# A change to a kernel

A Trainium2 kernel in Tile for eight cores. Each change is traced through the code before it is run; then its result is given, and at the end why.

## The inputs

From the reference program:

~~~python
kernel_name = 'mk_decoder_postln_d1_seqx_r8_79df36'
~~~

The reference program's inputs, by name, type and shape, before any split over the cores:

~~~text
x: bfloat16 [1, 1024, 128]
ctx_1024: bfloat16 [1, 6404, 128]
L0_attn_Wu: bfloat16 [128, 128]
L0_attn_bu: bfloat16 [128]
L0_attn_Wv: bfloat16 [128, 128]
L0_attn_bv: bfloat16 [128]
L0_attn_W1: bfloat16 [64, 64]
L0_attn_b1: bfloat16 [64]
L0_attn_W2: bfloat16 [64, 64]
L0_attn_b2: bfloat16 [64]
L0_attn_W3: bfloat16 [64, 128]
L0_attn_b3: bfloat16 [128]
L0_attn_Wo: bfloat16 [128, 128]
L0_attn_bo: bfloat16 [128]
L0_xattn_ln_l_w: bfloat16 [128]
L0_xattn_ln_l_b: bfloat16 [128]
L0_xattn_ln_c_w: bfloat16 [128]
L0_xattn_ln_c_b: bfloat16 [128]
L0_xattn_Wq: bfloat16 [128, 1024]
L0_xattn_Wkv: bfloat16 [128, 2048]
L0_xattn_Wo: bfloat16 [1024, 128]
L0_xattn_bo: bfloat16 [128]
L0_ffn_Wr: bfloat16 [8, 128]
L0_ffn_We: bfloat16 [8, 128, 128]
~~~

## The kernel

This version passes the check below. Parts that the changes do not touch are left out, as marked.

~~~python
import math
import ml_dtypes
import numpy as np
import concourse.bass as bass
import concourse.tile as tile
from concourse import mybir
from concourse.kernels.custom_comms.mesh import tile_mesh_einops_device
BF = mybir.dt.bfloat16
F32 = mybir.dt.float32
ACT = mybir.ActivationFunctionType
ALU = mybir.AluOpType
AX = mybir.AxisListType
ENG = mybir.EngineType
C8 = ("core_a", "core_b", "hbm")
GROUPS = [list(range(8))]
EPS = 1e-5
CAP = 385
E11 = float(np.exp(11.0))
EM11 = float(np.exp(-11.0))
RA, RB = 104, 96
def input_shard_spec():
    return {
        "L0_attn_Wu": (None, C8),
        "L0_attn_bu": (C8,),
        "L0_attn_Wv": (None, C8),
        "L0_attn_bv": (C8,),
        "L0_attn_W3": (None, C8),
        "L0_attn_b3": (C8,),
# ... lines 29 to 31 left out
def _tables():
    bf = ml_dtypes.bfloat16
    L, E = 1024, 64
    pos = np.arange(L, dtype=np.float64)[:, None]
    div = np.exp(np.arange(0, E, 2, dtype=np.float64) * -(math.log(10000.0) / E))
    pe = np.zeros((L, E))
    pe[:, 0::2] = np.sin(pos * div)
    pe[:, 1::2] = np.cos(pos * div)
    peT = pe.T.astype(np.float32)
    hi = peT.astype(bf)
    lo = (peT - hi.astype(np.float32)).astype(bf)
    pe_hl = np.concatenate([hi, lo], 0)
    th = np.pi * (2 * np.arange(128) + 1) / 256.0
    r = np.arange(128)
    t = np.arange(256)
    fwd = np.concatenate([np.cos(np.outer(r, th)), -np.sin(np.outer(r, th))], 1)
    inv = np.concatenate([np.cos(np.outer(th, t)), -np.sin(np.outer(th, t))], 1) / 128.0
    eye = np.eye(128)
    cen = eye - 1.0 / 128
    up = np.triu(np.ones((128, 128)), 1)
    sel = np.tile(np.eye(16), (8, 1))
    sel2 = np.zeros((128, 12))
    sel2[:24] = np.tile(np.eye(12), (2, 1))
    dec = np.exp(-0.01 * (np.arange(8)[None, :] * 128 + np.arange(128)[:, None])).astype(np.float32)
    ca = np.concatenate([eye, fwd], 1).astype(np.float32).astype(bf)
    cb = np.concatenate([inv, cen, up, sel, sel2], 1).astype(np.float32).astype(bf)
    return pe_hl, ca, cb, dec
def kernel(tc, ins, outs):
    nc = tc.nc
    out = outs[0]
    pe_np, ca_np, cb_np, dec_np = _tables()
    pe_d = nc.inline_tensor(pe_np, name="tab_pe")
    ca_d = nc.inline_tensor(ca_np, name="tab_ca")
    cb_d = nc.inline_tensor(cb_np, name="tab_cb")
    dec_d = nc.inline_tensor(dec_np, name="tab_dec")
    pid = nc.partition_id()
# ... lines 68 to 74 stand in the diff
        tc.psum_pool(name="psM", bufs=2) as psM,
        tc.manual_schedule(engines={ENG.PE, ENG.Activation, ENG.DVE}),
    ):
        def bank():
            return psM.tile([128, 512], F32, name="m", tag="m")
        def bankb():
            return psM.tile([128, 1024], BF, name="mb", tag="m")
        def sbank():
            return psS.tile([128, 2, 512], F32, name="S", tag="S")
        mm = nc.tensor.matmul
        V, A = nc.vector, nc.scalar
        pe = cp.tile([128, 1024], BF, name="pe")
        ca = cp.tile([128, 384], BF, name="ca")
        cb = cp.tile([128, 796], BF, name="cb")
        x_nat = cp.tile([128, 8, 128], BF, name="x_nat")
        cxa = cp.tile([RA, 4, 128], BF, name="cxa")
        cxb = cp.tile([RB, 4, 128], BF, name="cxb")
        cxt = cp.tile([4, 128], BF, name="cxt")
# ... lines 93 to 100 stand in the diff
        wkv = cp.tile([128, 2, 128], BF, name="wkv")
        wo2 = cp.tile([128, 128], BF, name="wo2")
        wr_n = cp.tile([8, 128], BF, name="wr_n")
        we = cp.tile([128, 8, 128], BF, name="we")
# ... lines 105 to 129 stand in the diff
        nc.sync.dma_start(wq[:], ins["L0_xattn_Wq"][:, :])
        nc.sync.dma_start(cxt[:], ctx[6400:6404, :])
        nc.sync.dma_start(wo2[:], ins["L0_xattn_Wo"][:, :])
        nc.gpsimd.dma_start(wr_n[:], ins["L0_ffn_Wr"][:, :])
        nc.gpsimd.dma_start(we[:], ins["L0_ffn_We"][:, :, :].rearrange("e d f -> d e f"))
        ident = ca[:, 0:128]
        fwd = ca[:, 128:384]
        inv = cb[:, 0:512]
        cen = cb[:, 512:640]
# ... lines 139 to 145 stand in the diff
        avg = cp.tile([128, 128], BF, name="avg")
        V.memset(avg[:], 1.0 / 128)
# ... lines 148 to 243 stand in the diff
            for w, src in ((0, vri), (1, vsw)):
                n = 8 - k
                t = wp.tile([128, 2, 8, 16], BF, name=f"t{w}{k}")
# ... lines 247 to 254 stand in the diff
            mm(pc, inv[:, ri * 256 : ri * 256 + 128], ys[:, ri], start=(ri == 0), stop=False, skip_group_check=True)
        for ri in range(2):
# ... lines 257 to 262 stand in the diff
            nc.tensor.transpose(pt[0:16, tb * 128 : tb * 128 + 128], yb[:, tb, :], ident)
        V.tensor_copy(ysend[:, 0:512], pt[0:16, 0:512])
        A.copy(ysend[:, 512:1024], pt[0:16, 512:1024])
        yT = cp.tile([128, 1024], BF, name="yT")
        tile_mesh_einops_device(tc, yT[:], ysend[:], repeat="R c n -> S (R c) n", replica_groups=GROUPS, stream="y")
# ... lines 268 to 274 stand in the diff
        colsb = cp.tile([128, 6], BF, name="colsb")
# ... lines 276 to 287 stand in the diff
        mm(pcol[:, 9:10], cen, colsb[:, 0:1], start=True, stop=True, skip_group_check=True)
        mm(pcol[:, 10:11], cen, colsb[:, 5:6], start=True, stop=True, skip_group_check=True)
        bcol = cp.tile([128, 8], F32, name="bcol")
# ... lines 291 to 300 stand in the diff
        def kv_mm(ci, pk, pvv):
            src, c, base = chunks[ci]
            flat = src[:].rearrange("p r s -> p (r s)")
            n = min(512, flat.shape[1] - c)
            mm(pk[:, 0:n], wkvf[:, 0, :], flat[:, c : c + n], start=True, stop=True)
            for i in range(n // 128):
                mm(pvv[:, i * 128 : i * 128 + 128], flat[:, c + i * 128 : c + i * 128 + 128], wkvf[:, 1, :], start=True, stop=True, skip_group_check=True)
            return base + c, n
        def kev(eng, o, n, pk):
            if eng is A:
                A.activation(kT[:, o : o + n], pk[:, 0:n], ACT.Identity, bias=b_k)
            else:
# ... lines 313 to 324 stand in the diff
            mm(dst, cen, xT[:, sl], start=True, stop=False)
            mm(dst, wo1[:], yT[:, sl], start=False, stop=False)
# ... lines 327 to 333 stand in the diff
        mm(pvar, avg[:], sq[:], start=True, stop=True)
        l2 = ep.tile([128, 256], F32, name="l2")
        A.activation(l2[:], pvar, ACT.Ln, bias=epsb[:, 1:2], scale=1.0 + EPS)
# ... lines 337 to 423 stand in the diff
                ps = bank()
                for w in range(2):
# ... lines 426 to 494 stand in the diff
                ts = slice(i * 128, i * 128 + 128)
                mm(lgp[:, 8 * i : 8 * i + 8], zh[:, ts], wrT[:], start=(i == 0), stop=False, skip_group_check=True)
                mm(lgp[:, 8 * i : 8 * i + 8], zl[:, ts], wrT[:], start=False, stop=True, skip_group_check=True)
# ... lines 498 to 557 stand in the diff
            nc.sync.dma_start(out[0, qs, :].rearrange("(a p) f -> p a f", p=128), ob[:])
        def qk(i):
            p, b = divmod(i, 25)
            S = psS.tile([128, 2, 2, NQ], F32, name="S", tag="S")
            for j in range(2):
                s0 = (b * 2 + j) * 128
                for c in range(2):
                    for h in range(2):
                        hs = slice(64 * h, 64 * h + 64)
                        mm(S[64 * c : 64 * c + 64, h, j, :], kT[hs, s0 + 64 * c : s0 + 64 * c + 64], qT[hs, p * NQ : p * NQ + NQ], start=True, stop=True, skip_group_check=True)
            return S
        ods = {0: None}
        def av(i):
            p, b = divmod(i, 25)
            if b == 0:
                ods[p] = psO.tile([128, 2, 2, NQ], F32, name="od")
            od, P = ods[p], Ps.pop(i)
            for j in range(2):
                s = b * 2 + j
                for oi in range(2):
                    for rh in range(2):
                        rs_ = slice(64 * rh, 64 * rh + 64)
                        for h in range(2):
                            w = vS[rs_, s, 64 * h : 64 * h + 64] if oi == 0 else ones[rs_, 0:64]
                            mm(od[64 * h : 64 * h + 64, rh, oi, :], w, P[rs_, h, j, :], start=(s == 0 and oi == 0), stop=(s == 49 and rh == 1), skip_group_check=True)
            if b == 24:
                ts = slice(32 * p, 32 * p + 4)
                for oi in range(2):
                    for h in range(2):
                        w = vT[ts, 64 * h : 64 * h + 64] if oi == 0 else ones[ts, 0:64]
                        mm(od[64 * h : 64 * h + 64, 0, oi, :], w, Pt[ts, h, :], start=False, stop=True, skip_group_check=True)
        def evac(p):
            od = ods[p]
            o1 = ep.tile([128, 2, NQ], F32, name="o1")
            V.tensor_copy(o1[:], od[:, 1])
# ... lines 593 to 604 stand in the diff
            V.tensor_scalar(P[:], P[:], E11, EM11, op0=ALU.min, op1=ALU.max)
# ... lines 606 to 636 stand in the diff
~~~

## The check

Each version is built for the chip and then run in the instruction-level simulator with its race detector on. The run must end, and the outputs must be finite and agree with the reference within bounds. A version can fail by a data race, a semaphore race, a deadlock, NaN or inf, wrong values, a read of memory that it has not written, or a refusal by the build. The simulator fills memory that was never written with NaN and refuses most reads of bytes that still belong to an earlier tile. Tile gives a tile its slot at its first write; tiles of one tag take their slots in the order in which the code first writes them, while other ready work may be reordered; a deadlock over slots is found when the kernel is built.

## Change 1, to the kernel above

~~~diff
--- before.py
+++ after.py
@@ -68,7 +68,7 @@
     with (
         tc.sbuf_pool(name="const", bufs=1) as cp,
         tc.sbuf_pool(name="work", bufs=1) as wp,
-        tc.sbuf_pool(name="ptile", bufs=5) as pp,
+        tc.sbuf_pool(name="ptile", bufs=7) as pp,
         tc.sbuf_pool(name="ep", bufs=2) as ep,
         tc.psum_pool(name="psS", bufs=2) as psS,
         tc.psum_pool(name="psO", bufs=1) as psO,
@@ -93,8 +93,9 @@
         w1 = cp.tile([128, 64], BF, name="w1")
         w2 = cp.tile([128, 64], BF, name="w2")
         w3 = cp.tile([128, 16], BF, name="w3")
+        b12 = cp.tile([128, 2], BF, name="b12")
         wuv = cp.tile([128, 32], BF, name="wuv")
-        row = cp.tile([1, 176 + 768], BF, name="row")
+        row = cp.tile([1, 48 + 768], BF, name="row")
         dec = cp.tile([128, 8], F32, name="dec")
         wo1 = cp.tile([128, 128], BF, name="wo1")
         wq = cp.tile([128, 128], BF, name="wq")
@@ -105,25 +106,27 @@
         ctx = ins["ctx_1024"][0]
         def rowload(eng, a, n, name):
             eng.dma_start(row[0:1, a : a + n], ins[name][:].unsqueeze(0))
-        nc.scalar.dma_start(pe[:], pe_d[:, :])
-        nc.sync.dma_start(ca[:], ca_d[:, :])
+        def dup(eng, dst, name, n):
+            eng.dma_start(dst, ins[name][:, :].unsqueeze(0).to_broadcast([2, 64, n]))
+        nc.sync.dma_start(cxa[:], ctx[bass.ds(pid * 800, 4 * RA), :].rearrange("(p j) d -> p j d", j=4))
+        dup(nc.scalar, w1[:], "L0_attn_W1", 64)
+        nc.sync.dma_start(pe[:], pe_d[:, :])
+        nc.scalar.dma_start(ca[:], ca_d[:, :])
         nc.sync.dma_start(x_nat[:], ins["x"][0].rearrange("(p a) d -> p a d", a=8))
-        nc.scalar.dma_start(w1[:], ins["L0_attn_W1"][:, :].unsqueeze(0).to_broadcast([2, 64, 64]))
-        rowload(nc.scalar, 0, 64, "L0_attn_b1")
-        nc.sync.dma_start(cxa[:], ctx[bass.ds(pid * 800, 4 * RA), :].rearrange("(p j) d -> p j d", j=4))
-        nc.scalar.dma_start(w2[:], ins["L0_attn_W2"][:, :].unsqueeze(0).to_broadcast([2, 64, 64]))
-        rowload(nc.gpsimd, 64, 64, "L0_attn_b2")
-        nc.scalar.dma_start(w3[:], ins["L0_attn_W3"][:, :].unsqueeze(0).to_broadcast([2, 64, 16]))
-        rowload(nc.gpsimd, 128, 16, "L0_attn_bu")
-        rowload(nc.gpsimd, 144, 16, "L0_attn_bv")
-        rowload(nc.gpsimd, 160, 16, "L0_attn_b3")
+        nc.scalar.dma_start(b12[:, 0:1], ins["L0_attn_b1"][:].unsqueeze(1).unsqueeze(0).to_broadcast([2, 64, 1]))
+        dup(nc.scalar, w2[:], "L0_attn_W2", 64)
+        nc.gpsimd.dma_start(b12[:, 1:2], ins["L0_attn_b2"][:].unsqueeze(1).unsqueeze(0).to_broadcast([2, 64, 1]))
+        rowload(nc.gpsimd, 0, 16, "L0_attn_bu")
+        rowload(nc.gpsimd, 16, 16, "L0_attn_bv")
+        rowload(nc.gpsimd, 32, 16, "L0_attn_b3")
         nc.sync.dma_start(wuv[:, 0:16], ins["L0_attn_Wu"][:, :])
         nc.sync.dma_start(wuv[:, 16:32], ins["L0_attn_Wv"][:, :])
+        dup(nc.sync, w3[:], "L0_attn_W3", 16)
         nc.gpsimd.dma_start(dec[:], dec_d[:, :])
+        nc.sync.dma_start(cxb[:], ctx[bass.ds(pid * 800 + 4 * RA, 4 * RB), :].rearrange("(p j) d -> p j d", j=4))
         nc.sync.dma_start(cb[:], cb_d[:, :])
-        nc.sync.dma_start(cxb[:], ctx[bass.ds(pid * 800 + 4 * RA, 4 * RB), :].rearrange("(p j) d -> p j d", j=4))
         for i, n in enumerate(["L0_attn_bo", "L0_xattn_ln_l_w", "L0_xattn_ln_l_b", "L0_xattn_ln_c_w", "L0_xattn_ln_c_b", "L0_xattn_bo"]):
-            rowload(nc.gpsimd, 176 + 128 * i, 128, n)
+            rowload(nc.gpsimd, 48 + 128 * i, 128, n)
         wkv_v = ins["L0_xattn_Wkv"][:, :].rearrange("d (g n) -> d g n", g=2)
         nc.sync.dma_start(wkv[:], wkv_v[:, :, bass.ds(pid * 128, 128)])
         nc.sync.dma_start(wo1[:], ins["L0_attn_Wo"][:, :])
@@ -139,7 +142,8 @@
         upm = cb[:, 640:768]
         sel = cb[:, 768:784]
         sel2 = cb[0:24, 784:796]
-        ones = cp.tile([128, 512], BF, name="ones")
+        A.preload_act_table_set("gelu_apprx_tanh_and_others")
+        ones = cp.tile([128, 128], BF, name="ones")
         V.memset(ones[:], 1.0)
         w3z = cp.tile([128, 2, 16], BF, name="w3z")
         V.memset(w3z[:], 0.0)
@@ -148,96 +152,101 @@
         epsb = cp.tile([128, 2], F32, name="epsb")
         V.memset(epsb[:, 0:1], EPS)
         V.memset(epsb[:, 1:2], EPS * EPS)
-        mhalf = cp.tile([128, 4], F32, name="mhalf")
+        mhalf = cp.tile([128, 16], F32, name="mhalf")
         V.memset(mhalf[:], -0.5)
+        econ = cp.tile([128, 2], F32, name="econ")
+        V.memset(econ[:], float(np.e))
         kTz = cp.tile([128, 4, 2, 128], BF, name="kTz")
-        V.memset(kTz[:], 0.0)
-        A.preload_act_table_set("gelu_apprx_tanh_and_others")
+        nc.gpsimd.memset(kTz[:], 0.0)
+        def cstat1(cx, mv, j, R):
+            st = ep.tile([R, 6], F32, name="bst")
+            V.bn_stats(st[:], cx[:, j, :])
+            V.bn_aggr(mv[:, j, :], st[:])
+        def prsqrt(o, i, R, n):
+            nc.gpsimd.tensor_scalar(o, i, EPS, None, op0=ALU.add)
+            nc.gpsimd.tensor_tensor(o, o, mhalf[0:R, 0:n], op=ALU.pow)
+        def crstd(mv, R, nm):
+            rs = wp.tile([R, 4], F32, name=f"crs{nm}")
+            prsqrt(rs[:], mv[:, :, 1], R, 4)
+            nm_ = wp.tile([R, 4], F32, name=f"cnm{nm}")
+            nc.gpsimd.tensor_tensor(nm_[:], mv[:, :, 0], rs[:], op=ALU.mult)
+            nc.gpsimd.tensor_scalar(nm_[:], nm_[:], -1.0, None, op0=ALU.mult)
+            return rs, nm_
+        def cnorm(cx, R, st, nm):
+            rs, nm_ = st
+            cn = wp.tile([R, 4, 128], BF, name=f"cn{nm}")
+            for j in range(4):
+                A.activation(cn[:, j, :], cx[:, j, :], ACT.Identity, bias=nm_[:, j : j + 1], scale=rs[:, j : j + 1])
+            return cn
+        cAa = cp.tile([128, 8, 4 * RA], BF, name="cAa")
+        cAb = cp.tile([128, 8, 4 * RB], BF, name="cAb")
+        cTa = cp.tile([128, 4 * RA], BF, name="cTa")
+        cTb = cp.tile([128, 4 * RB], BF, name="cTb")
+        def ctransp(cn, R, cT):
+            ps = bankb()
+            for j in range(4):
+                nc.tensor.transpose(ps[:, j * R : j * R + R], cn[:, j, :], ca[0:R, 0:R])
+            A.copy(cT[:], ps[:, 0 : 4 * R])
+        mva = wp.tile([RA, 4, 2], F32, name="mva")
+        mvb = wp.tile([RB, 4, 2], F32, name="mvb")
+        for j in range(4):
+            cstat1(cxa, mva, j, RA)
+        sta = crstd(mva, RA, "a")
+        b12f = cp.tile([128, 2], F32, name="b12f")
+        V.tensor_copy(b12f[:, 0:1], b12[:, 0:1])
         sc1 = sbank()
         for hf in range(2):
             hs = slice(64 * hf, 64 * hf + 64)
-            mm(sc1[hs, 0, :], w1[:], pe[:, hf * 512 : hf * 512 + 512], start=True, stop=False, skip_group_check=True)
+            mm(sc1[hs, 0, :], w1[:], pe[:, hf * 512 : hf * 512 + 512], start=True, stop=True, skip_group_check=True)
+        h1 = wp.tile([128, 512], BF, name="h1")
+        A.activation(h1[:], sc1[:, 0, :], ACT.Gelu_apprx_tanh, bias=b12f[:, 0:1])
+        xT = cp.tile([128, 1024], BF, name="xT")
+        xTv = xT[:].rearrange("d (p a) -> d a p", a=8)
+        px = [bankb(), bankb()]
+        pxv = [t[:, 0:512].rearrange("d (a p) -> d a p", a=4) for t in px]
+        for i in range(4):
+            nc.tensor.transpose(pxv[0][:, i, :], x_nat[:, i, :], ident)
+        V.tensor_copy(xTv[:, 0:4, :], pxv[0])
+        V.tensor_copy(b12f[:, 1:2], b12[:, 1:2])
         for hf in range(2):
             hs = slice(64 * hf, 64 * hf + 64)
-            mm(sc1[hs, 0, :], row[0:1, 0:64], ones[0:1, :], start=False, stop=True, skip_group_check=True)
-        h1 = wp.tile([128, 512], BF, name="h1")
-        A.activation(h1[:], sc1[:, 0, :], ACT.Gelu_apprx_tanh)
-        xT = cp.tile([128, 1024], BF, name="xT")
-        xTv = xT[:].rearrange("d (p a) -> d a p", a=8)
-        px = bankb()
-        for i in range(8):
-            nc.tensor.transpose(px[:, i * 128 : i * 128 + 128], x_nat[:, i, :], ident)
-        pxv = px[:].rearrange("d (a p) -> d a p", a=8)
-        V.tensor_copy(xTv[:, 0:4, :], pxv[:, 0:4, :])
-        A.copy(xTv[:, 4:8, :], pxv[:, 4:8, :])
-        def cstats(cx, R, nm):
-            mv = wp.tile([R, 4, 2], F32, name=f"mv{nm}")
-            for j in range(4):
-                st = ep.tile([R, 6], F32, name="bst")
-                V.bn_stats(st[:], cx[:, j, :])
-                V.bn_aggr(mv[:, j, :], st[:])
-            rs = wp.tile([R, 4], F32, name=f"crs{nm}")
-            nc.gpsimd.tensor_scalar(rs[:], mv[:, :, 1], EPS, None, op0=ALU.add)
-            nc.gpsimd.tensor_tensor(rs[:], rs[:], mhalf[0:R, :], op=ALU.pow)
-            return mv, rs
-        def cnorm(cx, R, mv, rs, nm):
-            cn = wp.tile([R, 4, 128], BF, name=f"cn{nm}")
-            for j in range(4):
-                V.tensor_scalar(cn[:, j, :], cx[:, j, :], mv[:, j, 0:1], rs[:, j : j + 1], op0=ALU.subtract, op1=ALU.mult)
-            return cn
-        mva, rsa = cstats(cxa, RA, "a")
-        for hf in range(2):
-            hs = slice(64 * hf, 64 * hf + 64)
-            mm(sc1[hs, 1, :], w2[hs, :], h1[hs, :], start=True, stop=False, skip_group_check=True)
-        for hf in range(2):
-            hs = slice(64 * hf, 64 * hf + 64)
-            mm(sc1[hs, 1, :], row[0:1, 64:128], ones[0:1, :], start=False, stop=True, skip_group_check=True)
+            mm(sc1[hs, 1, :], w2[hs, :], h1[hs, :], start=True, stop=True, skip_group_check=True)
         h2 = wp.tile([128, 512], BF, name="h2")
-        A.activation(h2[:], sc1[:, 1, :], ACT.Gelu_apprx_tanh)
-        A.preload_act_table_set("natural_log_exp_and_others")
+        for i in range(4, 8):
+            nc.tensor.transpose(pxv[1][:, i - 4, :], x_nat[:, i, :], ident)
+        V.tensor_copy(xTv[:, 4:8, :], pxv[1])
+        A.activation(h2[:], sc1[:, 1, :], ACT.Gelu_apprx_tanh, bias=b12f[:, 1:2])
         for hf in range(2):
             V.tensor_copy(w3z[64 * hf : 64 * hf + 64, hf, :], w3[64 * hf : 64 * hf + 64, :])
         sc2 = sbank()
         pu = sc2[:, 0, 0:256].rearrange("p (a c) -> p a c", a=8)
-        mm(pu, ones[0:1, 0:128], row[0:1, 128:160].unsqueeze(1).to_broadcast([1, 8, 32]), start=True, stop=False, skip_group_check=True)
+        ph = sc2[:, 0, 256:384].rearrange("p (a c) -> p a c", a=8)
+        mm(pu, ones[0:1, :], row[0:1, 0:32].unsqueeze(1).to_broadcast([1, 8, 32]), start=True, stop=False, skip_group_check=True)
+        mm(ph, ones[0:1, :], row[0:1, 32:48].unsqueeze(1).to_broadcast([1, 8, 16]), start=False, stop=False, skip_group_check=True)
         for tb in range(8):
             mm(pu[:, tb, :], xT[:, tb * 128 : tb * 128 + 128], wuv[:], start=False, stop=True, skip_group_check=True)
+        for tb in range(8):
+            mm(ph[:, tb, :], h2[:, (tb % 4) * 128 : (tb % 4) * 128 + 128], w3z[:, tb // 4, :], start=False, stop=True, skip_group_check=True)
         vb = wp.tile([128, 8, 16], BF, name="vb")
         V.tensor_copy(vb[:], pu[:, :, 16:32])
+        hd = wp.tile([128, 8, 16], BF, name="hd")
+        V.tensor_tensor(hd[:], ph, dec[:].unsqueeze(2).to_broadcast([128, 8, 16]), op=ALU.mult)
         ub = wp.tile([128, 8, 16], F32, name="ub")
+        A.copy(ub[:], pu[:, :, 0:16])
         def spectrum(bk, src):
             pv = bk.rearrange("p (b a c) -> p b a c", b=2, a=8)
             for ri in range(2):
                 mm(pv[:, ri], fwd[:, ri * 128 : ri * 128 + 128], src, start=True, stop=True, skip_group_check=True)
             return pv
         pv = spectrum(sc2[:, 1, 0:256], vb[:])
-        ph = sc2[:, 0, 256:384].rearrange("p (a c) -> p a c", a=8)
-        mm(ph, ones[0:1, 0:128], row[0:1, 160:176].unsqueeze(1).to_broadcast([1, 8, 16]), start=False, stop=False, skip_group_check=True)
-        for tb in range(8):
-            mm(ph[:, tb, :], h2[:, (tb % 4) * 128 : (tb % 4) * 128 + 128], w3z[:, tb // 4, :], start=False, stop=True, skip_group_check=True)
         vri = wp.tile([128, 2, 8, 16], BF, name="vri")
         vsw = wp.tile([128, 2, 8, 16], BF, name="vsw")
         V.tensor_copy(vri[:], pv)
+        pv = spectrum(sc2[:, 1, 256:512], hd[:])
+        hri = wp.tile([128, 2, 8, 16], BF, name="hri")
+        A.copy(hri[:], pv)
         V.tensor_scalar(vsw[:, 0], vri[:, 1], -1.0, None, op0=ALU.mult)
         V.tensor_copy(vsw[:, 1], vri[:, 0])
-        cna = cnorm(cxa, RA, mva, rsa, "a")
-        hd = wp.tile([128, 8, 16], BF, name="hd")
-        V.tensor_tensor(hd[:], ph, dec[:].unsqueeze(2).to_broadcast([128, 8, 16]), op=ALU.mult)
-        cAa = cp.tile([128, 8, 4 * RA], BF, name="cAa")
-        cAb = cp.tile([128, 8, 4 * RB], BF, name="cAb")
-        cTa = cp.tile([128, 4 * RA], BF, name="cTa")
-        cTb = cp.tile([128, 4 * RB], BF, name="cTb")
-        def ctransp(cn, R, cT, eng):
-            ps = bankb()
-            for j in range(4):
-                nc.tensor.transpose(ps[:, j * R : j * R + R], cn[:, j, :], ca[0:R, 0:R])
-            eng(cT[:], ps[:, 0 : 4 * R])
-        ctransp(cna, RA, cTa, A.copy)
-        tile_mesh_einops_device(tc, cAa[:], cTa[:], repeat="R p s -> S p R s", replica_groups=GROUPS, stream="c")
-        pv = spectrum(sc2[:, 1, 256:512], hd[:])
-        hri = wp.tile([128, 2, 8, 16], BF, name="hri")
-        V.tensor_copy(hri[:], pv)
-        A.copy(ub[:], pu[:, :, 0:16])
         py = bank()
         pyv = py[:, 0:256].rearrange("p (b a c) -> p b a c", b=2, a=8)
         for k in range(8):
@@ -247,8 +256,14 @@
                 hb = hri[:, w, k, :].unsqueeze(1).unsqueeze(1).to_broadcast([128, 2, n, 16])
                 V.tensor_tensor(t[:, :, 0:n, :], src[:, :, 0:n, :], hb, op=ALU.mult)
                 mm(pyv[:, :, k:8, :], ident, t[:, :, 0:n, :], start=(k == 0 and w == 0), stop=(k == 7 and w == 1), skip_group_check=True)
+        cna = cnorm(cxa, RA, sta, "a")
+        ctransp(cna, RA, cTa)
+        tile_mesh_einops_device(tc, cAa[:], cTa[:], repeat="R p s -> S p R s", replica_groups=GROUPS, stream="c")
+        A.preload_act_table_set("natural_log_exp_and_others")
         ys = wp.tile([128, 2, 8, 16], BF, name="ys")
         V.tensor_copy(ys[:], pyv)
+        cstat1(cxb, mvb, 0, RB)
+        cstat1(cxb, mvb, 1, RB)
         ps = bank()
         pc = ps[:, 0:128].rearrange("p (a c) -> p a c", a=8)
         for ri in range(2):
@@ -257,6 +272,9 @@
             mm(pc[:, 1:8, :], inv[:, ri * 256 + 128 : ri * 256 + 256], ys[:, ri, 0:7, :], start=False, stop=(ri == 1), skip_group_check=True)
         yb = wp.tile([128, 8, 16], BF, name="yb")
         V.tensor_tensor(yb[:], pc, ub[:], op=ALU.mult)
+        cstat1(cxb, mvb, 2, RB)
+        cstat1(cxb, mvb, 3, RB)
+        stb = crstd(mvb, RB, "b")
         ysend = wp.tile([16, 1024], BF, name="ysend")
         pt = bankb()
         for tb in range(8):
@@ -268,7 +286,7 @@
         sc3 = sbank()
         pcol = sc3[:, 0, 0:16]
         for i in range(6):
-            mm(pcol[:, i : i + 1], row[0:1, 176 + 128 * i : 304 + 128 * i], ones[0:1, 0:1], start=True, stop=True, skip_group_check=True)
+            mm(pcol[:, i : i + 1], row[0:1, 48 + 128 * i : 176 + 128 * i], ones[0:1, 0:1], start=True, stop=True, skip_group_check=True)
         cols = cp.tile([128, 6], F32, name="cols")
         V.tensor_copy(cols[:], pcol[:, 0:6])
         c_lw, c_cw = cols[:, 1:2], cols[:, 3:4]
@@ -276,12 +294,6 @@
         V.tensor_copy(colsb[:], pcol[:, 0:6])
         wkvf = cp.tile([128, 2, 128], BF, name="wkvf")
         V.tensor_scalar(wkvf[:], wkv[:], c_cw, None, op0=ALU.mult)
-        wqf = cp.tile([128, 128], BF, name="wqf")
-        V.tensor_scalar(wqf[:], wq[:], c_lw, 0.125, op0=ALU.mult, op1=ALU.mult)
-        wm = wp.tile([128, 1], F32, name="wm")
-        V.tensor_reduce(wm[:], wo1[:], axis=AX.X, op=ALU.add)
-        wmn = wp.tile([128, 128], BF, name="wmn")
-        V.tensor_scalar(wmn[:], avg[:], wm[:], -1.0, op0=ALU.mult, op1=ALU.mult)
         mm(pcol[:, 6:7], wq[:], colsb[:, 2:3], start=True, stop=True, skip_group_check=True)
         mm(pcol[:, 7:8], wkv[:, 0, :], colsb[:, 4:5], start=True, stop=True, skip_group_check=True)
         mm(pcol[:, 8:9], wkv[:, 1, :], colsb[:, 4:5], start=True, stop=True, skip_group_check=True)
@@ -291,10 +303,12 @@
         V.tensor_copy(bcol[:, 0:5], pcol[:, 6:11])
         V.tensor_scalar(bcol[:, 0:1], bcol[:, 0:1], 0.125, None, op0=ALU.mult)
         b_q, b_k, b_v, b_o1, b_o2, b_po = [bcol[:, i : i + 1] for i in range(6)]
-        mvb, rsb = cstats(cxb, RB, "b")
-        cnb = cnorm(cxb, RB, mvb, rsb, "b")
-        ctransp(cnb, RB, cTb, V.tensor_copy)
-        tile_mesh_einops_device(tc, cAb[:], cTb[:], repeat="R p s -> S p R s", replica_groups=GROUPS, stream="c")
+        wqf = cp.tile([128, 128], BF, name="wqf")
+        V.tensor_scalar(wqf[:], wq[:], c_lw, 0.125, op0=ALU.mult, op1=ALU.mult)
+        wm = wp.tile([128, 1], F32, name="wm")
+        V.tensor_reduce(wm[:], wo1[:], axis=AX.X, op=ALU.add)
+        wmn = wp.tile([128, 128], BF, name="wmn")
+        V.tensor_scalar(wmn[:], avg[:], wm[:], -1.0, op0=ALU.mult, op1=ALU.mult)
         kT = cp.tile([128, 6400], BF, name="kT")
         vS = cp.tile([128, 50, 128], BF, name="vS")
         chunks = [(cAa, c, 0) for c in range(0, 3328, 512)] + [(cAb, c, 3328) for c in range(0, 3072, 512)]
@@ -313,12 +327,22 @@
                 V.tensor_scalar(kT[:, o : o + n], pk[:, 0:n], b_k, None, op0=ALU.add)
         def vev(eng, o, n, pvv):
             (A.copy if eng is A else V.tensor_copy)(vS[:, o // 128 : (o + n) // 128, :], pvv[:, 0:n].rearrange("p (a c) -> p a c", c=128))
-        NPRE = 5
         od0 = psO.tile([128, 2, 512], F32, name="od")
-        for ci in range(NPRE):
-            o, n = kv_mm(ci, od0[:, 0, :], od0[:, 1, :])
-            kev(A, o, n, od0[:, 0, :])
-            vev(A, o, n, od0[:, 1, :])
+        kvb = [(od0[:, 0, :], od0[:, 1, :])]
+        kvn = [0]
+        def kv_pre(banks):
+            ci = kvn[0]
+            kvn[0] += 1
+            pk, pvv = banks if banks else (bank(), bank())
+            o, n = kv_mm(ci, pk, pvv)
+            kev(A, o, n, pk)
+            vev(V, o, n, pvv)
+        cnb = cnorm(cxb, RB, stb, "b")
+        kv_pre(kvb[0])
+        ctransp(cnb, RB, cTb)
+        tile_mesh_einops_device(tc, cAb[:], cTb[:], repeat="R p s -> S p R s", replica_groups=GROUPS, stream="c")
+        kv_pre(None)
+        kv_pre(kvb[0])
         x1 = cp.tile([128, 1024], F32, name="x1")
         qT = cp.tile([128, 1024], BF, name="qT")
         def zmm(dst, sl):
@@ -327,7 +351,7 @@
             mm(dst, wmn[:], yT[:, sl], start=False, stop=True)
         s0 = slice(0, 256)
         zt = sbank()
-        pz, pvar, pq = zt[:, 0, 0:256], zt[:, 1, 0:256], zt[:, 0, 256:512]
+        pz, pvar = zt[:, 0, 0:256], zt[:, 1, 0:256]
         zmm(pz, s0)
         sq = ep.tile([128, 256], BF, name="sq1")
         A.activation(sq[:], pz, ACT.Square, bias=b_o1)
@@ -337,87 +361,84 @@
         A.activation(l2[:], l2[:], ACT.Exp, scale=-0.5)
         lat = ep.tile([128, 256], BF, name="lat")
         V.scalar_tensor_tensor(lat[:], pz, b_o1, l2[:], op0=ALU.add, op1=ALU.mult)
+        pq0 = bank()
+        mm(pq0[:, 0:256], wqf[:], lat[:], start=True, stop=True)
         l1 = ep.tile([128, 256], F32, name="l1")
         A.activation(l1[:], pvar, ACT.Ln, bias=epsb[:, 0:1])
         A.activation(l1[:], l1[:], ACT.Exp, scale=-0.5)
-        pq0 = bank()
-        mm(pq0[:, 0:256], wqf[:], lat[:], start=True, stop=True)
         V.tensor_scalar(qT[:, s0], pq0[:, 0:256], b_q, None, op0=ALU.add)
         V.scalar_tensor_tensor(x1[:, s0], pz, b_o1, l1[:], op0=ALU.add, op1=ALU.mult)
+        kv_pre(kvb[0])
         wrT = cp.tile([128, 8], BF, name="wrT")
         vT = cp.tile([128, 128], BF, name="vT")
         Pt = cp.tile([128, 2, 256], BF, name="Pt")
-        ident32 = cp.tile([128, 128], F32, name="ident32")
         def bg_first():
-            for ci in range(NPRE, len(chunks)):
+            for ci in range(kvn[0], len(chunks)):
                 pk, pvv = bank(), bank()
                 o, n = kv_mm(ci, pk, pvv)
                 kev(V, o, n, pk)
-                yield
+                yield 1
                 vev(V, o, n, pvv)
-                yield
-            ps = bankb()
-            nc.tensor.transpose(ps[:, 0:8], wr_n[:], ca[0:8, 0:8])
-            V.tensor_copy(wrT[:], ps[:, 0:8])
+                yield 1
             st = ep.tile([4, 6], F32, name="bstt")
             mvt = wp.tile([4, 2], F32, name="mvt")
             V.bn_stats(st[:], cxt[:])
             V.bn_aggr(mvt[:], st[:])
             lt = wp.tile([4, 1], F32, name="lt")
-            A.activation(lt[:], mvt[:, 1:2], ACT.Ln, bias=epsb[0:4, 0:1])
-            A.activation(lt[:], lt[:], ACT.Exp, scale=-0.5)
+            prsqrt(lt[:], mvt[:, 1:2], 4, 1)
+            zs = wp.tile([128, 768], F32, name="zs")
+            sqr = wp.tile([128, 768], BF, name="sqr")
+            for c in range(3):
+                cs = slice(256 * c, 256 * c + 256)
+                ps = bank()
+                zmm(ps[:, 0:256], slice(256 + 256 * c, 512 + 256 * c))
+                yield 1
+                V.tensor_scalar(zs[:, cs], ps[:, 0:256], b_o1, None, op0=ALU.add)
+                V.tensor_tensor(sqr[:, cs], zs[:, cs], zs[:, cs], op=ALU.mult)
             cnt = wp.tile([4, 128], BF, name="cnt")
             V.tensor_scalar(cnt[:], cxt[:], mvt[:, 0:1], lt[:], op0=ALU.subtract, op1=ALU.mult)
-            yield
-            ps = bankb()
-            nc.tensor.transpose(ps[:, 0:4], cnt[:], ca[0:4, 0:4])
+            yield 1
+            ps = bank()
+            for b in range(6):
+                mm(ps[:, b : b + 1], sqr[:, 128 * b : 128 * b + 128], avg[:, 0:1], start=True, stop=True, skip_group_check=True)
+            psb = bankb()
+            nc.tensor.transpose(psb[:, 0:4], cnt[:], ca[0:4, 0:4])
+            nc.tensor.transpose(psb[:, 8:16], wr_n[:], ca[0:8, 0:8])
+            yield 1
+            rr = wp.tile([128, 12], F32, name="rr")
+            V.tensor_scalar(rr[:, 0:6], ps[:, 0:6], 1.0 + EPS, EPS * EPS, op0=ALU.mult, op1=ALU.add)
+            V.tensor_scalar(rr[:, 6:12], ps[:, 0:6], EPS, None, op0=ALU.add)
+            nc.gpsimd.tensor_tensor(rr[:], rr[:], mhalf[:, 0:12], op=ALU.pow)
             cTt = wp.tile([128, 4], BF, name="cTt")
-            V.tensor_copy(cTt[:], ps[:, 0:4])
-            yield
+            V.tensor_copy(cTt[:], psb[:, 0:4])
+            V.tensor_copy(wrT[:], psb[:, 8:16])
+            bvb = wp.tile([128, 1], BF, name="bvb")
+            V.tensor_copy(bvb[:], b_v)
+            yield 1
             ps = bank()
             mm(ps[:, 0:4], wkvf[:, 0, :], cTt[:], start=True, stop=True, skip_group_check=True)
+            mm(ps[:, 8:9], wo2[:], bvb[:], start=True, stop=True, skip_group_check=True)
             for p in range(4):
                 mm(ps[32 * p : 32 * p + 4, 128:256], cTt[:], wkvf[:, 1, :], start=True, stop=True, skip_group_check=True)
+            yield 1
             for p in range(4):
                 for h in range(2):
                     hs = slice(64 * h, 64 * h + 64)
                     V.tensor_scalar(kTz[hs, p, h, 32 * p : 32 * p + 4], ps[hs, 0:4], b_k[hs, :], None, op0=ALU.add)
+            V.tensor_copy(bcol[:, 5:6], ps[:, 8:9])
             for p in range(4):
                 V.tensor_copy(vT[32 * p : 32 * p + 4, :], ps[32 * p : 32 * p + 4, 128:256])
-            bvb = wp.tile([128, 1], BF, name="bvb")
-            V.tensor_copy(bvb[:], b_v)
-            yield
-            ps = bank()
-            mm(ps[:, 0:1], wo2[:], bvb[:], start=True, stop=True)
-            V.tensor_copy(bcol[:, 5:6], ps[:, 0:1])
-            zs = wp.tile([128, 768], F32, name="zs")
-            sqr = wp.tile([128, 768], BF, name="sqr")
-            for c in range(3):
-                ps = bank()
-                zmm(ps[:, 0:256], slice(256 + 256 * c, 512 + 256 * c))
-                yield
-                V.tensor_scalar(zs[:, 256 * c : 256 * c + 256], ps[:, 0:256], b_o1, None, op0=ALU.add)
-                V.tensor_tensor(sqr[:, 256 * c : 256 * c + 256], zs[:, 256 * c : 256 * c + 256], zs[:, 256 * c : 256 * c + 256], op=ALU.mult)
-            yield
-            ps = bank()
-            for b in range(6):
-                mm(ps[:, b : b + 1], sqr[:, 128 * b : 128 * b + 128], avg[:, 0:1], start=True, stop=True, skip_group_check=True)
-            yield
-            rr = wp.tile([128, 12], F32, name="rr")
-            V.tensor_scalar(rr[:, 0:6], ps[:, 0:6], 1.0 + EPS, EPS * EPS, op0=ALU.mult, op1=ALU.add)
-            V.tensor_scalar(rr[:, 6:12], ps[:, 0:6], EPS, None, op0=ALU.add)
-            A.activation(rr[:], rr[:], ACT.Ln)
-            A.activation(rr[:], rr[:], ACT.Exp, scale=-0.5)
-            yield
+            yield 2
             rhl = wp.tile([128, 24], BF, name="rhl")
             V.tensor_copy(rhl[:, 0:12], rr[:])
             V.tensor_tensor(rhl[:, 12:24], rr[:], rhl[:, 0:12], op=ALU.subtract)
-            yield
+            yield 1
             ps = bankb()
             nc.tensor.transpose(ps[0:24, 0:128], rhl[:], ident)
+            yield 1
             rT = wp.tile([24, 128], BF, name="rT")
             V.tensor_copy(rT[:], ps[0:24, 0:128])
-            yield
+            yield 1
             latr = wp.tile([128, 768], BF, name="latr")
             for c in range(3):
                 cs = slice(256 * c, 256 * c + 256)
@@ -426,69 +447,77 @@
                     for b in range(2):
                         k = 6 * w + 2 * c + b
                         mm(ps[:, w * 256 + b * 128 : w * 256 + b * 128 + 128], sel2[:, k : k + 1].to_broadcast([24, 128]), rT[:], start=True, stop=True, skip_group_check=True)
-                yield
+                yield 1
                 V.tensor_tensor(latr[:, cs], zs[:, cs], ps[:, 0:256], op=ALU.mult)
                 V.tensor_tensor(x1[:, 256 + 256 * c : 512 + 256 * c], zs[:, cs], ps[:, 256:512], op=ALU.mult)
-                yield
+                yield 1
                 ps = bank()
                 mm(ps[:, 0:256], wqf[:], latr[:, cs], start=True, stop=True)
-                yield
+                yield 1
                 V.tensor_scalar(qT[:, 256 + 256 * c : 512 + 256 * c], ps[:, 0:256], b_q, None, op0=ALU.add)
+                if c == 0:
+                    yield 1
+            yield 1
             ps = bank()
             pst = ps[:].rearrange("k (h q) -> k h q", h=2)
             for h in range(2):
                 for p in range(4):
                     mm(pst[:, h, :], kTz[:, p, h, :], qT[:, 256 * p : 256 * p + 256], start=(p == 0), stop=(p == 3), skip_group_check=True)
-            yield
+            yield 2
             A.activation(Pt[:], pst, ACT.Exp)
-            yield
+            yield 2
             V.tensor_scalar(Pt[:], Pt[:], E11, EM11, op0=ALU.min, op1=ALU.max)
         masks = cp.tile([128, 8, 8], BF, name="masks")
         NQ = 256
         def epilogue(p, os, last):
+            G = V if last else nc.gpsimd
             qs = slice(p * NQ, p * NQ + NQ)
             ld = ep.tile([128, NQ], F32, name="ld")
+            on = ep.tile([128, NQ], BF, name="on")
             if last:
                 A.activation(ld[:], os[:, 1, :], ACT.Ln)
                 A.activation(ld[:], ld[:], ACT.Exp, scale=-1.0)
+                V.tensor_tensor(on[:], os[:, 0, :], ld[:], op=ALU.mult)
             else:
-                for g in range(2):
-                    V.reciprocal(ld[:, g * 128 : g * 128 + 128], os[:, 1, g * 128 : g * 128 + 128])
-                    yield
-            on = ep.tile([128, NQ], BF, name="on")
-            V.tensor_tensor(on[:], os[:, 0, :], ld[:], op=ALU.mult)
-            yield
+                for g in range(4):
+                    gs = slice(g * 64, g * 64 + 64)
+                    V.reciprocal(ld[:, gs], os[:, 1, gs])
+                    yield 1
+                V.tensor_tensor(on[:], os[:, 0, :], ld[:], op=ALU.mult)
+                yield 1
             ps = bank()
             mm(ps[:, 0:NQ], wo2[:], on[:], start=True, stop=True)
-            yield
+            yield 1
             pout = ep.tile([128, NQ], BF, name="pout")
             V.tensor_scalar(pout[:], ps[:, 0:NQ], b_po, None, op0=ALU.add)
             rs = ep.tile([128, NQ], BF, name="rs")
             tile_mesh_einops_device(tc, rs[:], pout[:], rearrange="R (S a) n -> S (R a) n", replica_groups=GROUPS, stream="y")
-            for _ in range(4):
-                yield
+            yield 4
             ps = bank()
             mm(ps[0:16, 0:NQ], sel, rs[:], start=True, stop=True)
-            yield
+            yield 1
             a16 = ep.tile([16, NQ], BF, name="a16")
             V.tensor_copy(a16[:], ps[0:16, 0:NQ])
             at = ep.tile([128, NQ], BF, name="at")
             tile_mesh_einops_device(tc, at[:], a16[:], repeat="R c n -> S (R c) n", replica_groups=GROUPS, stream="y")
-            for _ in range(3):
-                yield
+            yield 4
             ps = bank()
             mm(ps[:, 0:NQ], cen, at[:], start=True, stop=True)
-            yield
+            yield 1
             zc = ep.tile([128, NQ], F32, name="zc")
             V.scalar_tensor_tensor(zc[:], ps[:, 0:NQ], b_o2, x1[:, qs], op0=ALU.add, op1=ALU.add)
+            yield 1
             zh = ep.tile([128, NQ], BF, name="zh")
             V.tensor_copy(zh[:], zc[:])
-            yield
             zl = ep.tile([128, NQ], BF, name="zl")
             V.tensor_tensor(zl[:], zc[:], zh[:], op=ALU.subtract)
             sq = ep.tile([128, NQ], BF, name="sq2")
-            V.tensor_tensor(sq[:], zh[:], zh[:], op=ALU.mult)
-            yield
+            if last:
+                A.activation(sq[:], zc[:], ACT.Square)
+            else:
+                yield 1
+                V.tensor_tensor(sq[:], zh[:], zh[:], op=ALU.mult)
+            yield 1
             ps = bank()
             lgp = ps[:, 256:274]
             for i in range(2):
@@ -498,60 +527,81 @@
                 mm(lgp[:, 16 + i : 17 + i], sq[:, ts], avg[:, 0:1], start=False, stop=True, skip_group_check=True)
                 mm(ps[:, ts], zh[:, ts], ident, start=False, stop=False, skip_group_check=True)
                 mm(ps[:, ts], zl[:, ts], ident, start=False, stop=True, skip_group_check=True)
-            yield
+            yield 1
             lg = ep.tile([128, 18], F32, name="lg")
             V.tensor_copy(lg[:], lgp)
             rsd = ep.tile([128, 2], F32, name="rsd")
-            A.activation(rsd[:], lg[:, 16:18], ACT.Ln, bias=epsb[:, 0:1])
-            A.activation(rsd[:], rsd[:], ACT.Exp, scale=-0.5)
+            if last:
+                A.activation(rsd[:], lg[:, 16:18], ACT.Ln, bias=epsb[:, 0:1])
+                A.activation(rsd[:], rsd[:], ACT.Exp, scale=-0.5)
+            else:
+                prsqrt(rsd[:], lg[:, 16:18], 128, 2)
             lgv = lg[:, 0:16].rearrange("p (a e) -> p a e", a=2)
             m8 = ep.tile([128, 2, 8], F32, name="m8")
             for i in range(2):
                 V.max(m8[:, i, :], lgv[:, i, :])
             mk = masks[:, 2 * p : 2 * p + 2, :]
             V.tensor_tensor(mk, lgv, m8[:, :, 1:2].to_broadcast([128, 2, 8]), op=ALU.is_ge)
-            wt = ep.tile([128, 2, 8], F32, name="wt")
-            V.tensor_tensor(wt[:], lgv, m8[:, :, 0:1].to_broadcast([128, 2, 8]), op=ALU.subtract)
-            yield
-            V.tensor_tensor(wt[:], wt[:], rsd[:].unsqueeze(2).to_broadcast([128, 2, 8]), op=ALU.mult)
-            A.activation(wt[:], wt[:], ACT.Exp)
-            acc = ep.tile([128, 2, 128], F32, name="acc")
-            for i in range(2):
-                V.tensor_scalar(acc[:, i, :], ps[:, 128 * i : 128 * i + 128], rsd[:, i : i + 1], None, op0=ALU.mult)
+            yield 1
+            mk1 = ep.tile([128, 2, 8], F32, name="mk1")
+            G.tensor_tensor(mk1[:], lgv, m8[:, :, 0:1].to_broadcast([128, 2, 8]), op=ALU.is_ge)
+            dm = ep.tile([128, 2], F32, name="dm")
+            G.tensor_tensor(dm[:], m8[:, :, 1], m8[:, :, 0], op=ALU.subtract)
+            G.tensor_tensor(dm[:], dm[:], rsd[:], op=ALU.mult)
+            if last:
+                A.activation(dm[:], dm[:], ACT.Exp)
+            else:
+                G.tensor_tensor(dm[:], econ[:], dm[:], op=ALU.pow)
             pp_ = ps[:, 288:304].rearrange("p (a e) -> p a e", a=2)
             mm(pp_, upm, mk, start=False, stop=False, skip_group_check=True)
             for j in range(2 * p):
-                mm(pp_, ones[:, 0:128], masks[:, j : j + 1, :].to_broadcast([128, 2, 8]), start=False, stop=False, skip_group_check=True)
-            mm(pp_[:, 1, :], ones[:, 0:128], masks[:, 2 * p, :], start=False, stop=True, skip_group_check=True)
-            yield
-            V.tensor_tensor(wt[:], wt[:], mk, op=ALU.mult)
+                mm(pp_, ones[:], masks[:, j : j + 1, :].to_broadcast([128, 2, 8]), start=False, stop=False, skip_group_check=True)
+            mm(pp_[:, 1, :], ones[:], masks[:, 2 * p, :], start=False, stop=True, skip_group_check=True)
+            yield 1
+            kp = ep.tile([128, 2, 8], F32, name="kp")
+            V.scalar_tensor_tensor(kp[:], pp_, float(CAP) - 0.5, mk, op0=ALU.is_lt, op1=ALU.mult)
+            acc = ep.tile([128, 2, 128], F32, name="acc")
+            V.tensor_copy(acc[:], ps[:, 0:256].rearrange("p (a f) -> p a f", a=2))
+            yield 3
             dn = ep.tile([128, 2], F32, name="dn")
-            V.tensor_reduce(dn[:], wt[:], axis=AX.X, op=ALU.add)
+            V.tensor_scalar(dn[:], dm[:], 1.0, None, op0=ALU.add)
             V.reciprocal(dn[:], dn[:])
-            V.tensor_tensor(dn[:], dn[:], rsd[:], op=ALU.mult)
-            V.tensor_tensor(wt[:], wt[:], dn[:].unsqueeze(2).to_broadcast([128, 2, 8]), op=ALU.mult)
-            V.scalar_tensor_tensor(wt[:], pp_, float(CAP) - 0.5, wt[:], op0=ALU.is_lt, op1=ALU.mult)
+            V.tensor_scalar(dm[:], dn[:], -1.0, 1.0, op0=ALU.mult, op1=ALU.add)
+            V.tensor_tensor(dn[:], dn[:], dm[:], op=ALU.subtract)
+            wt = ep.tile([128, 2, 8], F32, name="wt")
+            V.tensor_tensor(wt[:], mk1[:], dn[:].unsqueeze(2).to_broadcast([128, 2, 8]), op=ALU.mult)
+            V.tensor_tensor(wt[:], wt[:], dm[:].unsqueeze(2).to_broadcast([128, 2, 8]), op=ALU.add)
+            V.tensor_tensor(wt[:], wt[:], kp[:], op=ALU.mult)
+            for g in range(2):
+                pxs = [bank(), bank()]
+                for i in range(2):
+                    mm(pxs[i][:], zh[:, i * 128 : i * 128 + 128], we[:, g * 4 : g * 4 + 4, :].rearrange("d e f -> d (e f)"), start=True, stop=True)
+                yield 1
+                for e in range(4):
+                    for i in range(2):
+                        V.scalar_tensor_tensor(
+                            acc[:, i, :], pxs[i][:, e * 128 : e * 128 + 128], wt[:, i, g * 4 + e : g * 4 + e + 1], acc[:, i, :], op0=ALU.mult, op1=ALU.add
+                        )
+                    if e < 3:
+                        yield 1
+            yield 1
+            mv2 = ep.tile([128, 2, 2], F32, name="mv2")
+            sts = [ep.tile([128, 6], F32, name=f"bst2{i}") for i in range(2)]
             for i in range(2):
-                for g in range(2):
-                    px_ = bank()
-                    mm(px_[:], zh[:, i * 128 : i * 128 + 128], we[:, g * 4 : g * 4 + 4, :].rearrange("d e f -> d (e f)"), start=True, stop=True)
-                    yield
-                    for e in range(4):
-                        V.scalar_tensor_tensor(
-                            acc[:, i, :], px_[:, e * 128 : e * 128 + 128], wt[:, i, g * 4 + e : g * 4 + e + 1], acc[:, i, :], op0=ALU.mult, op1=ALU.add
-                        )
-                        if e == 1:
-                            yield
-            yield
-            mv2 = ep.tile([128, 2, 2], F32, name="mv2")
+                V.bn_stats(sts[i][:], acc[:, i, :])
             for i in range(2):
-                st = ep.tile([128, 6], F32, name="bst2")
-                V.bn_stats(st[:], acc[:, i, :])
-                V.bn_aggr(mv2[:, i, :], st[:])
+                V.bn_aggr(mv2[:, i, :], sts[i][:])
+            yield 1
             rs3 = ep.tile([128, 2], F32, name="rs3")
-            A.activation(rs3[:], mv2[:, :, 1], ACT.Ln, bias=epsb[:, 0:1])
-            A.activation(rs3[:], rs3[:], ACT.Exp, scale=-0.5)
-            yield
+            G.tensor_tensor(rs3[:], mv2[:, :, 1], rsd[:], op=ALU.mult)
+            G.tensor_tensor(rs3[:], rs3[:], rsd[:], op=ALU.mult)
+            if last:
+                A.activation(rs3[:], rs3[:], ACT.Ln, bias=epsb[:, 0:1])
+                A.activation(rs3[:], rs3[:], ACT.Exp, scale=-0.5)
+            else:
+                prsqrt(rs3[:], rs3[:], 128, 2)
+            G.tensor_tensor(rs3[:], rs3[:], rsd[:], op=ALU.mult)
+            yield 3
             ob = ep.tile([128, 2, 128], BF, name="ob")
             for i in range(2):
                 V.tensor_scalar(ob[:, i, :], acc[:, i, :], mv2[:, i, 0:1], rs3[:, i : i + 1], op0=ALU.subtract, op1=ALU.mult)
@@ -593,12 +643,19 @@
             os = ep.tile([128, 2, NQ], F32, name="os")
             V.tensor_tensor(os[:], od[:, 0], o1[:], op=ALU.add)
             return os
-        N = 100
+        N, LAG = 100, 3
         Ss = {0: qk(0), 1: qk(1)}
         Ps = {}
-        bgs = [bg_first()]
+        bgs = [[bg_first(), 0]]
         pending = []
         hold = False
+        def av_next():
+            k = pending.pop(0)
+            av(k)
+            if k % 25 == 24:
+                p = k // 25
+                return p, evac(p)
+            return None
         for i in range(N):
             P = pp.tile([128, 2, 2, NQ], BF, name="P")
             A.activation(P[:], Ss.pop(i)[:], ACT.Exp)
@@ -606,31 +663,33 @@
             Ps[i] = P
             if i + 2 < N:
                 Ss[i + 2] = qk(i + 2)
-            if i >= 1:
-                pending.append(i - 1)
+            if i >= LAG:
+                pending.append(i - LAG)
             if hold:
                 hold = False
             else:
-                while pending:
-                    k = pending.pop(0)
-                    av(k)
-                    if k % 25 == 24:
-                        p = k // 25
-                        bgs.append(epilogue(p, evac(p), False))
-                        hold = True
+                for _ in range(2):
+                    if pending:
+                        done = av_next()
+                        if done:
+                            bgs.append([epilogue(*done, False), i + 2])
+                            hold = True
+                            break
+            n = 0
+            for b in list(bgs):
+                while n < (2 if i < 14 else 1) and b[1] <= i:
+                    try:
+                        w = next(b[0])
+                        b[1] = i + w if w > 1 or n else i
+                        n += 1
+                    except StopIteration:
+                        bgs.remove(b)
                         break
-            for _ in range(2 if i < 25 or i % 25 >= 18 else 1):
-                while bgs:
-                    try:
-                        next(bgs[0])
-                        break
-                    except StopIteration:
-                        bgs.pop(0)
+        pending += range(N - LAG, N)
+        while bgs:
+            for _ in bgs.pop(0)[0]:
+                pass
         while pending:
-            av(pending.pop(0))
-        av(N - 1)
-        while bgs:
-            for _ in bgs.pop(0):
-                pass
-        for _ in epilogue(3, evac(3), True):
+            done = av_next()
+        for _ in epilogue(*done, True):
             pass
~~~

### Trace

1. Hunks, in order.
 - Pools: `ptile` goes from 5 to 7 slots.
 - Constants: `b12` is added, and `row` shrinks to 48 + 768 entries.
 - Loads: they are reordered, with the helper `dup`; `b1` and `b2` go to `b12`; row offsets move to 0, 16, 32 and 48.
 - Setup: the preload moves up, `ones` is [128, 128], `mhalf` is 16 wide, `econ` is new, `kTz` is cleared by GpSimd. The context norm splits into `cstat1`, `prsqrt`, `crstd` and `cnorm`.
 - First MLP: the bias comes from `b12f`; `px` becomes two `m` tiles; the definition of `ph` (still in `sc2` bank 0) and its matmuls move up next to those of `pu`.
 - First exchange: it moves after the convolution loop. `cxb` statistics are spread out.
 - Columns: row offset 48; `wqf`, `wm` and `wmn` move later.
 - KV: `kv_pre` replaces the five-chunk loop.
 - `bg_first`: reordered, and its yields now carry numbers.
 - `epilogue`: more GpSimd work, two-way softmax, `pxs` pairs of `m` tiles, numbered yields.
 - Main loop: `LAG` is 3, `av` runs at most twice per trip, and generators are scheduled by a ready time and a step limit.

2. Space. `P` is [128, 2, 2, 256] in bf16, or 2048 bytes per partition, so two more slots add 4096 bytes. `row` and `ones` shrink, by 256 and 768 bytes. The total is not formed here, and growth is small. PSUM: `psS` takes 2 x 2 banks, `psO` 2, `psM` 2, which is 8 of 8 and unchanged.

3. Are the shifted row offsets consistent? Loads write 0:16, 16:32, 32:48, and 48 + 128i. Reads are `row[0:1, 0:32]`, `row[0:1, 32:48]` and `48 + 128 * i : 176 + 128 * i`. The last is 688:816, and 816 is the width. They agree. `b12[:, 0:1]` and `b12[:, 1:2]` are loaded before the copies into `b12f`, and each copy precedes the `activation` call that reads it.

4. Does `ph` with `start=False` accumulate on old data in `sc2` bank 0? The first matmul there is `mm(pu, ..., start=True, ...)`, and it writes columns 0:256 on all 128 partitions. The Trainium skill's PSUM page says such a matmul clears the written-bits of the whole bank in the quadrants it writes, so `ph` at 256:384 finds clear bits and overwrites. No later `start=True` hits that bank before `ph` is read. Closed.

5. Is GpSimd handed PSUM? The operands of the `G.` lines are `lgv` (a view of `lg`, SBUF), `m8`, `dm`, `rsd`, `mk1`, `econ`, `mv2` and `rs3`, all in SBUF. `prsqrt` in `bg_first` reads `mvt`, also SBUF. `mhalf[:, 0:12]` fits its 16 columns. Closed.

6. The `kv_pre` calls: chunks 0, 2 and 3 use `od0`, chunk 1 uses two `m` tiles, so `kvn[0]` is 4 when `bg_first` begins. The first three read only columns of `cAa`, whose exchange is issued earlier; chunk 3 also lies in `cAa` (0:3328). No wait on a later exchange appears.

7. Chunk count: `range(0, 3328, 512)` gives 7 and `range(0, 3072, 512)` gives 6, so 13; `bg_first` has 9 left, two yields each.

8. Scheduling rule: `while n < (2 if i < 14 else 1) and b[1] <= i`, with `b[1] = i + w if w > 1 or n else i`. For `w` = 1, a trip below 14 takes two steps and a later trip takes one. A `yield 2` puts the ready time at `i + 2`.

9. Hand run of `bg_first`.
 - Steps 1 to 18 (chunks 4 to 12) run in trips 0 to 8.
 - Trip 9: steps 19 and 20, `zmm` c = 0 and 1.
 - Trip 10: step 21, `zmm` c = 2; step 22, `cnt`.
 - Trip 11: step 23, `avg` matmuls and transposes; step 24, `rr`, `cTt`, `wrT`.
 - Trip 12: step 25, `wkvf` matmuls; step 26, `kTz` and `vT`, then `yield 2`, so ready at 14.
 - Trip 13: skipped.
 - Trips 14, 15, 16: `rhl`, its transpose, `rT`.
 - Trips 17 to 20: c = 0, with `qT[:, 256:512]` written in trip 20.
 - Trips 21 to 24: c = 1, with `qT[:, 512:768]` written in trip 24, where the `sel2` matmuls of c = 2 also run.
 - Trips 25, 26, 27: c = 2, with `qT[:, 768:1024]` in trip 27.
 - Trip 28: the `pst` matmuls, then `yield 2`, ready at 30.
 - Trip 30: `A.activation(Pt[:], pst, ACT.Exp)`, then `yield 2`, ready at 32.
 - Trip 32: the clamp `V.tensor_scalar(Pt[:], Pt[:], E11, EM11, ...)`.

10. Is `kT` ahead of `qk`? In trip i, `qk(i + 2)` needs columns below 256(i + 3). Chunks 0 to 3 + i are done by then: 2048 columns against 768 at i = 0, and all 6400 after trip 8. Closed. `qT` for p = 1 is first needed by `qk(25)` in trip 23, and it was written in trip 20. Closed.

11. Is `Pt` ahead of `av`? `av(i)` with `b == 24` runs `mm(od[64 * h : 64 * h + 64, 0, oi, :], w, Pt[ts, h, :], start=False, ...)`. The first such call is `av(24)`. The line `if i >= LAG: pending.append(i - LAG)` adds 24 in trip 27. From trip 3 on one entry is added per trip and up to two are taken, and `hold` is still False, so there is no backlog. `av(24)` is therefore issued in trip 27, before that trip's background step.

12. At that point `bg_first` has finished step 39. The `pst` matmuls come in trip 28 and the first write of `Pt` in trip 30. No printed line writes `Pt` earlier: it is created by `Pt = cp.tile([128, 2, 256], BF, name="Pt")`, with no memset. So four tensor-engine matmuls (two `oi`, two `h`) read `Pt[0:4, h, :]` three trips before its first write.

13. Could scheduling move the read behind the write? Dependencies follow program order, and here the read comes first, so a later write can only be ordered after it. The pool is also under `manual_schedule` for the tensor, scalar and vector engines. `Pt` also gets its slot only at the first write, so the read has no valid data under any order.

14. Did the earlier version avoid this? Its limit `2 if i < 25` let about 40 yields end by roughly trip 20, and `av(24)` came in trip 25. The cut to 14 together with the `yield 2` waits moves the write to trip 30, while `LAG` = 3 moves the read only to trip 27. The count explains the difference.

15. Remaining places, briefly. `vT` is written in trip 12 and read in trip 27. `b_po` is written in trip 12. `epilogue(0)` is ready at 29, and in trips 29 and 31 it does only reciprocals, so no `m` tile is contended with `pst`. In the `pxs` part both `m` tiles are held, but all yields there are 1 and the first generator has priority, so another cannot slip in. No deadlock shows.

16. Forecast. One fault is certain on every schedule: the read of `Pt` by `av(24)` in trip 27 against its first write in trip 30. It should be met as a read of memory never written. NaN spreading to the output would be the same fault seen later. Nothing found earlier stops the build.

Verdict before the run: it reads memory that it has not written, or goes out of bounds (chance of passing: 4 in 100).

### Result

The version was refused by the build.

~~~text
AssertionError: tensor_tensor on nc.gpsimd: is_ge with in0 dt.float32, in1 dt.float32 and out dt.float32 has no Pool-engine datapath: with a floating-point out the Pool engine runs only pow, or add, subtract and mult on floating-point inputs (neuron-cc: NCC_IBIR766 "the Pool engine only supports pow/add/subtract/mult for float TensorTensor", or NCC_IXCG966 / NCC_IXCG083 when in0 is a 32- or 64-bit integer); use nc.vector.tensor_tensor
~~~

## Trying a fix

The build refuses a Pool `tensor_tensor` with `is_ge`, float32 inputs and a float32 output. The change set it off with `G.tensor_tensor(mk1[:], lgv, ..., op=ALU.is_ge)`: `G = V if last else nc.gpsimd` picks Pool for `epilogue(0)` first. Step 5 asked only about PSUM. The other printed Pool `tensor_tensor` calls use pow, subtract or mult, so only this comparison must move to the vector engine; moving `G` as a whole would lose the offload.

Behind it lies the fault of steps 11 and 12: `av(24)` reads `Pt` in trip 27, but its exp is issued in trip 30. The limit `i < 14` is too short. A repair needs exp and clamp by trip 26; a longer two-step phase gives this, while a larger `LAG` would hold more `P` slots.

~~~diff
--- before.py
+++ after.py
@@ -545,5 +545,5 @@
             yield 1
             mk1 = ep.tile([128, 2, 8], F32, name="mk1")
-            G.tensor_tensor(mk1[:], lgv, m8[:, :, 0:1].to_broadcast([128, 2, 8]), op=ALU.is_ge)
+            V.tensor_tensor(mk1[:], lgv, m8[:, :, 0:1].to_broadcast([128, 2, 8]), op=ALU.is_ge)
             dm = ep.tile([128, 2], F32, name="dm")
             G.tensor_tensor(dm[:], m8[:, :, 1], m8[:, :, 0], op=ALU.subtract)
@@ -678,5 +678,5 @@
             n = 0
             for b in list(bgs):
-                while n < (2 if i < 14 else 1) and b[1] <= i:
+                while n < (2 if i < 20 else 1) and b[1] <= i:
                     try:
                         w = next(b[0])
~~~

The vector engine already runs the same comparison for `mk`. With limit 20, trips 14 to 19 take steps 27 to 38, trips 20 to 22 take 39 to 41, exp comes in trip 24 and the clamp in trip 26, before `av(24)`. `bg_first` ends before `epilogue(0)` starts, so their `m` tiles cannot interleave, and no space is added. Another refusal or an ordering fault in the large rewrite, hidden until now, remains the main risk. Chance of passing: 80 in 100.

The patched version passed the check.

The patched version passed, so moving `mk1` to `V` cures the refusal and keeps the rest of the Pool offload. It gives up one Pool comparison and part of the one-step phase, which now begins at trip 20. No run tested the `mk1` hunk alone, so the `Pt` fault rests on the count, which without the limit hunk puts the first write in trip 30, after the read in trip 27. The patched version was not run on a chip.

## Why change 1 failed

The rule comes from the message: in a `tensor_tensor` with a floating-point output the Pool engine runs only pow, or add, subtract and mult on floating-point inputs, and a comparison is none of these. Before the change the epilogue's only comparison of this kind, the one for `mk`, ran on `V`, and the softmax weights needed no second mask. The builder stops as it traces the first epilogue that sends a comparison to Pool, so nothing runs.

On a chip. The build refuses this version, so no program exists and nothing reaches a chip.

The trace in hindsight. Step 5 is true as far as it goes but stops short. It listed the `G.` operands as SBUF and closed, without checking the op and dtype of each line. The printed `op=ALU.is_ge` with F32 `lg`, `m8` and `mk1` held what was needed, given the message's Pool rule. Step 16's "Nothing found earlier stops the build" rests on that gap, and its forecast that the check would meet the `Pt` read is wrong for the same reason.

The `Pt` finding of steps 9 to 13 recounts. The refusal came first, so that read was never run, and neither result confirms it by itself. By the count the patched version does not have it: with a limit of 20, `Pt` is first written in trip 24 and clamped in trip 26, before the read in trip 27.

Step 15's trips also recount: in trips 29 and 31 `bg_first` is still waiting for its ready times 30 and 32, so `epilogue(0)` takes the single step there.

To carry over. When elementwise instructions move to `nc.gpsimd`, check each one's op together with its input and output dtypes against what the Pool engine runs, as well as whether its operands are in PSUM.
